# Residual layer, gated MLP and low-rank layers with per-batch adapters

A Trainium2 kernel in raw Bass, and a series of changes to it. Each change is traced through the code, then its result is given.

The kernel takes 2048 tokens in four blocks of 512 and carries each through a `head` (first layer) and a `mid` (gate, up, down and the factors of two low-rank layers); the first `head` runs alone, each of three rounds of a `Fori` runs a `mid` and the next block's `head`, and the last `mid` follows. SP streams 80 pieces of weights and adapter factors per block through the four slots of `raw`, counted on `raw_full`. The scalar engine rounds weights and activations to a high part (`whi`, `xhi`), the vector engine subtracts to get the low part (`wlo`, `xlo`), and `split_done` and `a_done` report both to the tensor engine. The tensor engine accumulates high and low products in the PSUM banks `acc` and `tps`, and `slot_done` hands the weight buffers back. Ahead of its `Fori`, SP also loads the constants `mask_sb`, `bias_sb` and `picks_in`, on `const_in` and `picks_landed`.

## The inputs

The reference program's inputs, by name, type and shape:

~~~text
x: float32 [8, 256, 1024]
itok_B_0_23: int32 [8]
itok_B_2_6: int32 [8]
itok_B_4_50: int32 [8]
itok_B_3_7: int32 [8]
L0_cond_W: float32 [1024, 1024]
L0_cond_b: float32 [1024]
L0_cond_lora_As: float32 [32, 1024, 16]
L0_cond_lora_Bs: float32 [32, 16, 1024]
L1_cond_W_gate: float32 [2752, 1024]
L1_cond_W_up: float32 [2752, 1024]
L1_cond_W_down: float32 [1024, 2752]
L1_cond_A_gate: float32 [1, 16, 16, 1024]
L1_cond_B_gate: float32 [1, 16, 2752, 16]
L1_cond_A_up: float32 [1, 16, 16, 1024]
L1_cond_B_up: float32 [1, 16, 2752, 16]
L1_cond_A_down: float32 [1, 16, 16, 2752]
L1_cond_B_down: float32 [1, 16, 1024, 16]
L2_cond_A: float32 [64, 1024, 16]
L2_cond_B: float32 [64, 16, 1024]
L3_cond_A: float32 [8, 1024, 16]
L3_cond_B: float32 [8, 16, 1024]
~~~

## The kernel

This version passes the check below. Parts that the changes do not touch are left out, as marked.

~~~python
from contextlib import ExitStack
import numpy as np
import concourse.bass as bass
from concourse import mybir
ALU = mybir.AluOpType
ACT = mybir.ActivationFunctionType
F32 = mybir.dt.float32
F32R = mybir.dt.float32r
I32 = mybir.dt.int32
P = 128
TOKENS, H, F, RANK = 2048, 1024, 2752, 16
BATCH = 256
TB = 512
NTB = TOKENS // TB
NB = TB // BATCH
KH = H // P
FULL = F // P
FT = FULL + 1
TAIL = F - FULL * P
GRP = 4 * RANK
SCALE0, SCALE1 = 2.0, 0.5
I_A0 = 0
I_L0 = 1
I_AG = I_L0 + KH
I_GU = I_AG + 1
I_LAST_UP = I_GU + 2 * FT - 1
I_DN = I_GU + 2 * FT
I_S2 = I_DN + 3 * KH
I_S3 = I_S2 + 1
NPIECE = I_S3 + 1
RAWS = 4
assert NPIECE % RAWS == 0 and TAIL * 2 == P
BCOL = KH * P
DCOL = BCOL + P
RAW = DCOL + NB * RANK
SPL = DCOL + P
UVCOL = 2 * P * NB
A2COL = UVCOL + NB * RANK
DN_TILES = (8, 8, 6)
LOADS = [0] * NPIECE
# ... lines 41 to 51 left out
SLOT_LOADS = [sum(LOADS[s::RAWS]) for s in range(RAWS)]
def landed(idx):
    return sum(LOADS[idx % RAWS:idx + 1:RAWS])
def wnum(idx):
    return idx - 1 if idx < I_AG else idx - 2 if idx <= I_LAST_UP else idx - 3
NW = wnum(I_S2)
PC_RAW = NPIECE // RAWS
PC_SPLIT = ((NW + 1) // 2, NW // 2)
N_A = 3 * KH
class At:
    def __init__(self, t, off=0):
        self.t, self.off = t, off
    def __call__(self, per_block, n):
        return self.t * per_block + (self.off * per_block + n)
FIRST_OUT = 3
FOLD_AT = (3, 6)
UV_AT = 4
HALVES = [slice(h * BCOL // 2, (h + 1) * BCOL // 2) for h in range(2)]
FIRST_K = 4
PICK_HI0, PICK_LO0, PICK_HI1, PICK_LO1, SUM1, V_HI, V_LO, NPICK = range(8)
def adapted_layers(nc, x, bias, idx, w0, wgu, wdn, a0, agu, b0, bg, bu, ad, bd, uf, vf, a2, s2, s3, masks,
                   picks, out):
    with ExitStack() as ctx:
        def sb(name, shape, dt):
            return ctx.enter_context(nc.sbuf_tensor(name, shape, dt))
        def sem(name):
            return ctx.enter_context(nc.semaphore(name))
# ... lines 79 to 89 left out
        fold_lo = sb("fold_lo", [P, P], F32R)
        pick = sb("pick", [P, NPICK, P], F32R)
        bx = sb("bx", [P, 2, BCOL], F32R)
        r0 = sb("r0", [P, TB], F32R)
        r1 = sb("r1", [P, TB], F32R)
        r2 = sb("r2", [P, TB], F32R)
        scratch = sb("scratch", [P, TB], F32)
        whi = sb("whi", [P, 2, SPL], F32R)
        wlo = sb("wlo", [P, 2, BCOL], F32R)
        raw = sb("raw", [P, RAWS, RAW], F32)
        bias_sb = sb("bias_sb", [P, KH], F32)
        mask_sb = sb("mask_sb", [P, 2], F32)
        idx_sb = sb("idx_sb", [1, NTB * 4 * NB], I32)
        acc = [ctx.enter_context(nc.psum_tensor(f"acc{i}", [P, TB], F32)) for i in range(4)]
        tps = [ctx.enter_context(nc.psum_tensor(f"tps{i}", [P, TB], F32)) for i in range(4)]
        T0, TD, TV = range(3)
        t_bank = [tps[0], tps[3], tps[3]]
        t_rows = [r0, r0, r2]
        GU, UV = range(2)
        pair_bank = [tps[0], tps[1]]
        pick_bank = [(tps[1], tps[2]), (tps[2], tps[3])]
        fold_bank = [tps[1], tps[2]]
        x4_bank = [tps[1], tps[2], tps[3]]
        idx_in = sem("idx_in")
        const_in = sem("const_in")
        picks_landed = sem("picks_landed")
        zeroed = sem("zeroed")
        x_full = [sem(f"x_full{k}") for k in range(KH)]
        raw_full = [sem(f"raw_full{s}") for s in range(RAWS)]
        first_in = [sem(f"first_in{h}") for h in range(2)]
        first_hi = sem("first_hi")
        first_split = sem("first_split")
        hi_done = sem("hi_done")
        split_done = [sem(f"split_done{s}") for s in range(RAWS)]
        slot_done = [sem(f"slot_done{s}") for s in range(2)]
        pick_done = sem("pick_done")
        last_up_done = sem("last_up_done")
        t_full = [sem(f"t_full{n}") for n in range(3)]
        h_ready = [sem(f"h_ready{n}") for n in range(3)]
        r_done = [sem(f"r_done{n}") for n in range(3)]
        gu_full = sem("gu_full")
        pair_hi_done = [sem(f"pair_hi_done{n}") for n in range(2)]
        pair_split = [sem(f"pair_split{n}") for n in range(2)]
        picked = [sem(f"picked{n}") for n in range(2)]
        rows_ready = [sem(f"rows_ready{n}") for n in range(2)]
        fold_sum = sem("fold_sum")
# ... lines 136 to 151 left out
        def of_batch(tile, j):
            return tile[GRP * j:GRP * (j + 1), BATCH * j:BATCH * (j + 1)]
        def pair_cols(tile, j, part):
            return tile[:, :, GRP * j:GRP * (j + 1)].rearrange("p k (t q) -> p t k q", t=2)[
                :, :, :, RANK * part:RANK * (part + 1)]
        def pair_raw(s, j):
            return raw[:, s, 2 * P * j:2 * P * (j + 1)].rearrange("p (t k r) -> p t k r", t=2, k=KH)
        def a2_cols(part):
            return ga[:].rearrange("p k (b q) -> p b k q", b=NB)[:, :, :, RANK * part:RANK * (part + 1)]
        def a2_raw(s):
            return raw[:, s, A2COL:A2COL + P * NB].rearrange("p (b k r) -> p b k r", b=NB, k=KH)
# ... lines 163 to 166 left out
        def _(sp):
            def load_piece(at, idx0, step, per_step, parts):
                s = idx0 % RAWS
                n = at(PC_RAW, idx0 // RAWS)
                if not (isinstance(n, int) and n == 0):
                    sp.wait_ge(split_done[s], n + step * (per_step // RAWS))
                for dst, src in parts:
                    sp.dma_start(dst(s), src).then_inc(raw_full[s], 16)
            def cols(a, b):
                return lambda s: raw[:, s, a:b]
            def rows(j, a, b):
                return lambda s: raw[GRP * j:GRP * (j + 1), s, a:b]
            def of(array, i):
                return array[bass.ds(i, 1)].rearrange("o p c -> (o p) c")
            def of2(array, i, k):
                return array[bass.ds(i, 1), bass.ds(k, 1)].rearrange("o q p c -> (o q p) c")
            def adapter(t, kind, top):
                return [sp.value_load(idx_sb[0:1, bass.ds(t * (4 * NB) + (NB * kind + j), 1)],
                                      min_val=0, max_val=top.shape[0] - 1) for j in range(NB)]
            def a0_piece(at, e0):
                load_piece(at, I_A0, 0, 0, [(cols(P * j, P * (j + 1)), of(a0, e0[j])) for j in range(NB)])
            def l0_piece(at, i, m, e0, weights=True):
                load_piece(at, I_L0 + m, i, RAWS,
                           ([(cols(0, BCOL), of(w0, i * RAWS + m))] if weights else [])
                           + [(rows(j, BCOL, DCOL), of2(b0, e0[j], i * RAWS + m)) for j in range(NB)])
            def gate_up(at, i, f0, e1, before=(True, True)):
                for h in range(2):
                    f = i * 2 + (f0 + h)
# ... lines 195 to 205 left out
            def mid(t, at):
                e1, e2, e3 = adapter(t, 1, agu), adapter(t, 2, uf), adapter(t, 3, vf)
                load_piece(at, I_AG, 0, 0, [(cols(2 * P * j, 2 * P * (j + 1)), of(agu, e1[j])) for j in range(NB)])
                gate_up(at, 0, 0, e1, (False, True))
                with sp.Fori(0, (FT - 4) // 2) as i:
                    gate_up(at, i, 2, e1)
                gate_up(at, 0, FT - 2, e1)
                load_piece(at, I_LAST_UP, 0, 0,
                           [(rows(j, BCOL, DCOL), of2(bu, e1[j], FT - 1)) for j in range(NB)]
                           + [(cols(DCOL + RANK * j, DCOL + RANK * (j + 1)), of2(ad, e1[j], FT - 2)) for j in range(NB)]
                           + [(cols(2 * P * j, 2 * P * j + P), of(uf, e2[j])) for j in range(NB)]
                           + [(cols(2 * P * j + P, 2 * P * j + 2 * P), of(vf, e3[j])) for j in range(NB)]
                           + [(cols(UVCOL + RANK * j, UVCOL + RANK * (j + 1)), of2(ad, e1[j], FT - 1))
                              for j in range(NB)]
                           + [(cols(A2COL + P * j, A2COL + P * (j + 1)), of(a2, e2[j])) for j in range(NB)])
                with sp.Fori(0, 2) as i:
                    for m in range(4):
                        for q in range(3):
                            w = DN_TILES[q] * P
                            c = sum(DN_TILES[:q]) * P
                            load_piece(at, I_DN + 3 * m + q, i, 3 * 4,
                                       [(cols(0, w), of(wdn, i * 4 + m)[:, c:c + w])]
                                       + ([(rows(j, w, w + P), of2(bd, e1[j], i * 4 + m)) for j in range(NB)]
                                          if q == 2 else []))
                load_piece(at, I_S2, 0, 0, [(rows(j, 0, BCOL), of(s2, e2[j])) for j in range(NB)])
                load_piece(at, I_S3, 0, 0, [(rows(j, 0, BCOL), of(s3, e3[j])) for j in range(NB)])
            sp.dma_start(idx_sb[:], idx).then_inc(idx_in, 16)
            for h in range(2):
                sp.dma_start(raw[:, I_L0, HALVES[h]], w0[0][:, HALVES[h]]).then_inc(first_in[h], 16)
                sp.dma_start(res[:, h, :], x[0, h]).then_inc(x_full[h], 16)
            sp.wait_ge(idx_in, 16)
            at = At(0)
            e0 = adapter(0, 0, a0)
            sp.dma_start(res[:, 2, :], x[0, 2]).then_inc(x_full[2], 16)
            a0_piece(at, e0)
            for k in range(3, KH):
                sp.dma_start(res[:, k, :], x[0, k]).then_inc(x_full[k], 16)
                if k == 4:
                    sp.dma_start(mask_sb[:], masks).then_inc(const_in, 16)
                    l0_piece(at, 0, 0, e0, weights=False)
            sp.dma_start(bias_sb[:], bias).then_inc(const_in, 16)
            for m in range(1, KH):
                l0_piece(at, 0, m, e0)
                if m == 2:
                    sp.dma_start(picks_in, picks).then_inc(picks_landed, 16)
            with sp.Fori(0, NTB - 1) as t:
                mid(t, At(t))
                e0 = adapter(t + 1, 0, a0)
                a0_piece(At(t, 1), e0)
                with sp.Fori(0, KH // RAWS) as i:
                    for m in range(RAWS):
                        l0_piece(At(t, 1), i, m, e0)
            mid(NTB - 1, At(NTB - 1))
        @block.scalar
        def _(act):
            def rounded(dst, src, scale=1.0):
                return nc.scalar.activation(dst, src, ACT.Copy, scale=scale)
# ... lines 263 to 274 left out
            def wait_raw(at, idx, i=0, per_step=0):
                s = idx % RAWS
                step = landed(idx + per_step) - landed(idx)
                act.wait_ge(raw_full[s], at(16 * SLOT_LOADS[s], 16 * landed(idx)) + i * (16 * step))
            def split_hi(at, idx, i=0, per_step=0, main=BCOL, up=True, before=False, last=True):
                s, w = idx % RAWS, wnum(idx)
                wait_raw(at, idx, i, per_step)
# ... lines 282 to 291 left out
            def rows_hi(at, n, sem_before, value):
                act.wait_ge(t_full[n], at(1, 1))
                if sem_before is not None:
                    act.wait_ge(sem_before, value)
                diagonal(scratch[:].bitcast(F32R), t_bank[n]).then_inc(h_ready[n], 1)
            def pair_rows_hi(at, n):
                if n == UV:
                    act.wait_ge(x_used, at(2 * KH, 2 * KH))
                else:
                    act.wait_ge(gu_full, at(1, 1))
                diagonal(r1, pair_bank[n]).then_inc(pair_hi_done[n], 1)
            def fold(at, h):
                act.wait_ge(fold_sum, at(2, h + 1))
                if h == 0:
                    rounded(fold_hi[:].rearrange("p (b g r) -> p b g r", b=NB, g=4), fold_src()
                            ).then_inc(fold_rounded, 1)
                else:
                    for j in range(NB):
                        p = slice(GRP * j, GRP * j + GRP // 2)
                        ins = rounded(pick[p, V_HI, :], fold_bank[1][p, 0:P])
                    ins.then_inc(fold_rounded, 1)
            def x_hi(src, k):
                rounded(xhi[:, k, :], src[:, k, :]).then_inc(a_hi, 1)
# ... lines 315 to 331 left out
            def a0_hi(at):
                wait_raw(at, I_A0)
                for j in range(NB):
                    ins = factor_hi(ax0[:, :, GRP * j:GRP * (j + 1)],
                                    raw[:, I_A0, P * j:P * (j + 1)].rearrange("p (k r) -> p k r", r=RANK), SCALE0)
                ins.then_inc(hi_done, 1)
            def last_rows(at, sem_before, value):
                rows_hi(at, TV, sem_before, value)
                act.wait_ge(picked[UV], at(1, 1))
                diagonal(r1, pick_bank[UV][0]).then_inc(rows_ready[UV], 1)
            def store(t, at, h):
                m = h - FIRST_OUT - 1
# ... lines 344 to 347 left out
            def start(at):
                for k in range(KH):
                    if k < 2:
                        act.wait_ge(first_in[k], 16)
                        rounded(whi[:, 0, HALVES[k]], raw[:, I_L0, HALVES[k]]).then_inc(first_hi, 1)
                    act.wait_ge(x_full[k], 16)
                    x_hi(res, k)
# ... lines 355 to 359 left out
            def head(at, prev=None):
                if not prev:
                    start(at)
                for k in range(KH if prev else 0):
                    act.wait_ge(x_full[k], at(16, 16))
                    act.wait_ge(x_used, prev[1](2 * KH, KH + k + 1))
                    x_hi(res, k)
                    if k == UV_AT:
                        pair_rows_hi(prev[1], UV)
                split_hi(at, I_L0 + 1)
                if prev:
                    rows_hi(at, T0, r_done[TD], prev[1](1, 1))
                else:
                    rows_hi(at, T0, None, 0)
                for m in range(KH):
                    if m == 1 and prev:
                        last_rows(prev[1], r_done[T0], at(1, 1))
                    if m and prev:
                        store(*prev, 2 * m - 2)
                        store(*prev, 2 * m - 1)
                    if m == KH - 2:
                        wait_raw(at, I_AG)
                        act.wait_ge(slot_done[1], at(PC_SPLIT[1], 3))
                        pair_hi(I_AG % RAWS, SCALE1).then_inc(hi_done, 1)
                        split_hi(at, I_GU)
                    elif m < KH - 2:
                        split_hi(at, I_L0 + m + 2)
            def mid(t, at, more):
                for k in range(KH):
                    act.wait_ge(x1_done, at(KH, k + 1))
                    act.wait_ge(x_used, at(2 * KH, k + 1))
                    x_hi(res, k)
                split_hi(at, I_GU + 1)
                pair_rows_hi(at, GU)
                act.wait_ge(picked[GU], at(1, 1))
                diagonal(r1, pick_bank[GU][0]).then_inc(rows_ready[GU], 1)
                diagonal(r2, pick_bank[GU][1]).then_inc(rows_ready[GU], 1)
                with act.Fori(0, (FT - 2) // 2) as i:
                    for f in range(2):
                        split_hi(at, I_GU + 2 * (f + 1), i, RAWS)
                        silu(at, f, i)
                        split_hi(at, I_GU + 2 * (f + 1) + 1, i, RAWS, before=True)
                        hidden_hi(at, f, i)
                f = FT - 2
                split_hi(at, I_GU + 2 * (f + 1))
                silu(at, f)
                split_hi(at, I_LAST_UP, main=0, before=True, last=False)
                act.wait_ge(gu_full, at(1, 1))
                s = I_LAST_UP % RAWS
                pair_hi(s, 1.0)
                rounded(a2_cols(0), a2_raw(s))
                factor_hi(ax0[:, 0, :].rearrange("p (b c) -> p b c", b=NB),
                          raw[:, s, UVCOL:UVCOL + NB * RANK].rearrange("p (b r) -> p b r", b=NB),
                          SCALE1).then_inc(hi_done, 1)
                split_hi(at, I_DN, up=False)
                hidden_hi(at, f)
                split_hi(at, I_DN + 1, up=False)
                silu(at, FT - 1)
                hidden_hi(at, FT - 1)
                for d in range(3 * KH):
                    m = d // 3
                    if more and d == 3 * KH - 1:
                        split_hi(At(at.t, at.off + 1), I_L0)
                    if d % 3 == 2:
                        act.wait_ge(x2_done, at(KH, m + 1))
                        x_hi(res2, m)
                        if more:
                            act.dma_start(res[:, m, :], x[bass.ds(t + 1, 1), m].rearrange("o p c -> (o p) c")
                                          ).then_inc(x_full[m], 16)
                    if d + 2 < 3 * KH:
                        q = (d + 2) % 3
                        split_hi(at, I_DN + d + 2, main=DN_TILES[q] * P, up=q == 2)
                    if d == 0:
                        rows_hi(at, TD, prod_done, at(FT, FT + 1))
                    if d in FOLD_AT:
                        fold(at, FOLD_AT.index(d))
                    if d == 3 * KH - 3:
                        for k in (I_S2, I_S3):
                            wait_raw(at, k)
                            rounded(bx[:, k - I_S2, :], raw[:, k % RAWS, 0:BCOL]).then_inc(hi_done, 1)
                    if more and d == 3 * KH - 3:
                        a0_hi(At(at.t, at.off + 1))
            act.sem_inc(out_done, 16)
            act.wait_ge(zeroed, 1)
            nc.scalar.activation(scratch[:, 0:1], r0[:, 0:1].bitcast(F32), ACT.Silu)
            head(At(0))
            act.wait_ge(picks_landed, 16)
            rounded(pick[:].rearrange("p n c -> p (n c)"), picks_in).then_inc(pick_done, 1)
            with act.Fori(0, NTB - 1) as t:
                mid(t, At(t), True)
                head(At(t, 1), (t, At(t)))
            t, at = NTB - 1, At(NTB - 1)
            mid(t, at, False)
            pair_rows_hi(at, UV)
            last_rows(at, r_done[TD], at(1, 1))
            for m in range(KH):
                store(t, at, m + FIRST_OUT + 1)
            act.wait_ge(out_done, 16 + 16 * KH * NTB)
        @block.vector
        def _(dve):
# ... lines 460 to 469 left out
            def up_rows(dst, src):
                return nc.vector.scalar_tensor_tensor(dst, dst.bitcast(F32), mask_sb[:, 1:2], src, ALU.mult, ALU.add)
            def split_lo(at, idx, i=0, per_step=0, main=BCOL, up=True, before=False, last=True):
                s, b = idx % RAWS, wnum(idx) % 2
                dve.wait_ge(hi_done, at(NPIECE, idx + 1) + i * per_step)
                if main:
                    ins = nc.vector.tensor_tensor(wlo[:, b, 0:main], raw[:, s, 0:main],
                                                  whi[:, b, 0:main].bitcast(F32), ALU.subtract)
                if up:
                    c = slice(main or BCOL, (main or BCOL) + P)
                    ins = up_rows(whi[:, b, c], raw[:, s, c])
                if before:
                    ins = factor_lo(whi[:, b, DCOL:SPL].rearrange("p (b c) -> p b c", b=NB),
                                    raw[:, s, DCOL:RAW].rearrange("p (b r) -> p b r", b=NB), SCALE1)
                if last:
                    ins.then_inc(split_done[s], 1)
            def rows_lo(at, n):
                dve.wait_ge(h_ready[n], at(1, 1))
                if n == TV:
                    dve.wait_ge(picked[UV], at(1, 1))
                for j in range(NB):
                    ins = nc.vector.scalar_tensor_tensor(of_batch(t_rows[n], j), of_batch(scratch, j),
                                                         mask_sb[GRP * j:GRP * (j + 1), 0:1],
                                                         of_batch(t_bank[n], j), ALU.mult, ALU.add)
                ins.then_inc(r_done[n], 1)
            def pair_rows_lo(at, n):
                dve.wait_ge(pair_hi_done[n], at(1, 1))
                for j in range(NB):
                    ins = nc.vector.tensor_tensor(of_batch(r2, j), of_batch(pair_bank[n], j),
                                                  of_batch(r1, j).bitcast(F32), ALU.subtract)
                ins.then_inc(pair_split[n], 1)
            def fold(at, h):
                dve.wait_ge(fold_rounded, at(2, h + 1))
                if h == 0:
                    def four(tile):
                        return tile[:].rearrange("p (b g r) -> p b g r", b=NB, g=4)
                    nc.vector.tensor_tensor(four(fold_lo), fold_src(), four(fold_hi).bitcast(F32), ALU.subtract
                                            ).then_inc(fold_split, 1)
                else:
                    for j in range(NB):
                        p = slice(GRP * j, GRP * j + GRP // 2)
                        ins = nc.vector.tensor_tensor(pick[p, V_LO, :], fold_bank[1][p, 0:P],
                                                      pick[p, V_HI, :].bitcast(F32), ALU.subtract)
                    ins.then_inc(fold_split, 1)
            def x_lo(at, src, layer, k):
                dve.wait_ge(a_hi, at(N_A, layer * KH + k + 1))
                nc.vector.tensor_tensor(xlo[:, k, :], src[:, k, :], xhi[:, k, :].bitcast(F32),
                                        ALU.subtract).then_inc(a_done, 1)
            def product(at, f, i=0):
                dve.wait_ge(silu_done, at(FT, f + 1) + i * 2)
                if f == FT - 1:
                    nc.vector.tensor_tensor(acc[2][0:TAIL, :], scratch[0:TAIL, :], acc[2][TAIL:P, :],
                                            ALU.mult).then_inc(prod_done, 1)
                else:
                    w = wnum(I_GU + 2 * f + 1)
                    dve.wait_ge(slot_done[1], at(PC_SPLIT[1], w // 2 + 1) + i * 2)
                    up = acc[2 * (f % 2) + 1][:]
                    nc.vector.tensor_tensor(up, scratch[:], up, ALU.mult).then_inc(prod_done, 1)
            def hidden_lo(at, f, i=0):
                dve.wait_ge(act_hi, at(FT, f + 1) + i * 2)
                if f < FULL:
                    k = slice(f, f + 1) if isinstance(i, int) else bass.ds(i * 2 + f, 1)
# ... lines 532 to 535 left out
                else:
                    nc.vector.tensor_tensor(tail[TAIL:P, :], acc[2][0:TAIL, :], tail[0:TAIL, :].bitcast(F32),
                                            ALU.subtract).then_inc(act_done, 1)
            def a0_lo(at):
                dve.wait_ge(hi_done, at(NPIECE, I_A0 + 1))
                for j in range(NB):
                    ins = factor_lo(ax0[:, :, GRP * j:GRP * (j + 1)],
                                    raw[:, I_A0, P * j:P * (j + 1)].rearrange("p (k r) -> p k r", r=RANK), SCALE0)
                ins.then_inc(split_done[I_A0], 1)
            def x4_chunk(at, h):
                m = h - FIRST_OUT
                if 0 <= m < KH:
                    dve.wait_ge(x4_sum, at(KH, m + 1))
                    y = res2[:, m, :]
                    nc.vector.tensor_tensor(y, x4_bank[m % 3][:], y, ALU.add).then_inc(x4_done, 1)
            def x1_chunk(at, m):
                dve.wait_ge(slot_done[m % 2], at(PC_SPLIT[m % 2], m // 2 + 1))
                y = res[:, m, :]
                nc.vector.scalar_tensor_tensor(y, acc[m % 4][:], bias_sb[:, m:m + 1], y,
                                               ALU.add, ALU.add).then_inc(x1_done, 1)
            def start(at):
                for k in range(KH):
                    if k < 2:
                        dve.wait_ge(first_hi, k + 1)
                        nc.vector.tensor_tensor(wlo[:, 0, HALVES[k]], raw[:, I_L0, HALVES[k]],
                                                whi[:, 0, HALVES[k]].bitcast(F32), ALU.subtract
                                                ).then_inc(first_split, 1)
                    x_lo(at, res, 0, k)
                    if k == FIRST_K - 1:
                        a0_lo(at)
                dve.wait_ge(const_in, 32)
                split_lo(at, I_L0, main=0)
            def head(at, prev=None):
                if not prev:
                    start(at)
                for k in range(KH if prev else 0):
                    x_lo(at, res, 0, k)
                    if k == UV_AT:
                        pair_rows_lo(prev, UV)
                split_lo(at, I_L0 + 1)
                rows_lo(at, T0)
                for m in range(KH):
                    if m == 1 and prev:
                        rows_lo(prev, TV)
                    if m and prev:
                        x4_chunk(prev, 2 * m - 2)
                        x4_chunk(prev, 2 * m - 1)
                    if m < KH - 1:
                        x1_chunk(at, m)
                    if m == KH - 2:
                        dve.wait_ge(hi_done, at(NPIECE, I_AG + 1))
                        pair_lo(I_AG % RAWS, SCALE1).then_inc(split_done[I_AG % RAWS], 1)
                        split_lo(at, I_GU)
                    elif m < KH - 2:
                        split_lo(at, I_L0 + m + 2)
            def mid(at, more):
                for k in range(KH):
                    if k == KH - 1:
                        x1_chunk(at, k)
                    x_lo(at, res, 1, k)
                split_lo(at, I_GU + 1)
                pair_rows_lo(at, GU)
                with dve.Fori(0, (FT - 2) // 2) as i:
                    for f in range(2):
                        split_lo(at, I_GU + 2 * (f + 1), i, RAWS)
                        product(at, f, i)
                        split_lo(at, I_GU + 2 * (f + 1) + 1, i, RAWS, before=True)
                        hidden_lo(at, f, i)
                f = FT - 2
                split_lo(at, I_GU + 2 * (f + 1))
                product(at, f)
                split_lo(at, I_LAST_UP, main=0, before=True, last=False)
                s = I_LAST_UP % RAWS
                pair_lo(s, 1.0)
                nc.vector.tensor_tensor(a2_cols(1), a2_raw(s), a2_cols(0).bitcast(F32), ALU.subtract)
                factor_lo(ax0[:, 0, :].rearrange("p (b c) -> p b c", b=NB),
                          raw[:, s, UVCOL:UVCOL + NB * RANK].rearrange("p (b r) -> p b r", b=NB),
                          SCALE1).then_inc(split_done[s], 1)
                split_lo(at, I_DN, up=False)
                hidden_lo(at, f)
                split_lo(at, I_DN + 1, up=False)
                product(at, FT - 1)
                hidden_lo(at, FT - 1)
                dve.wait_ge(out_done, at(16 * KH, 16))
                for d in range(3 * KH):
                    m = d // 3
                    if d % 3 == 2:
                        w = wnum(I_DN + d)
                        dve.wait_ge(slot_done[w % 2], at(PC_SPLIT[w % 2], w // 2 + 1))
                        nc.vector.tensor_tensor(res2[:, m, :], acc[m % 4][:], res[:, m, :], ALU.add).then_inc(x2_done, 1)
                        if more and m == KH - 1:
                            split_lo(At(at.t, at.off + 1), I_L0)
                        x_lo(at, res2, 2, m)
                    if d + 2 < 3 * KH:
                        q = (d + 2) % 3
                        split_lo(at, I_DN + d + 2, main=DN_TILES[q] * P, up=q == 2)
                    if d == 0:
                        rows_lo(at, TD)
                    if d in FOLD_AT:
                        fold(at, FOLD_AT.index(d))
                    if d == 3 * KH - 3:
                        for k in (I_S2, I_S3):
                            dve.wait_ge(hi_done, at(NPIECE, k + 1))
                            up_rows(bx[:, k - I_S2, :], raw[:, k % RAWS, 0:BCOL]).then_inc(split_done[k % RAWS], 1)
                    if more and d == 3 * KH - 3:
                        a0_lo(At(at.t, at.off + 1))
            for n, r in enumerate((r0, r1, r2)):
                nc.vector.memset(r[:].bitcast(F32), 0.0).then_inc(zeroed, 1)
            dve.wait_ge(zeroed, 3)
            dve.sem_inc(prod_done, 1)
            head(At(0))
            with dve.Fori(0, NTB - 1) as t:
                mid(At(t), True)
                head(At(t, 1), At(t))
            at = At(NTB - 1)
            mid(at, False)
            pair_rows_lo(at, UV)
            rows_lo(at, TV)
            for m in range(KH):
                x4_chunk(at, m + FIRST_OUT)
        @block.tensor
        def _(pe):
            def mm(dst, stationary, moving, start, stop):
                return pe.matmul(dst, stationary, moving, start=start, stop=stop)
            def wait_piece(at, idx, i=0, per_step=0):
                s = idx % RAWS
                pe.wait_ge(split_done[s], at(PC_RAW, idx // RAWS + 1) + i * (per_step // RAWS))
            def thrice(dst, b, j, hi, lo, start):
                c = slice(j * P, (j + 1) * P)
# ... lines 665 to 667 left out
            def width(dst, b, chunks=range(KH), last=False):
                for k in chunks:
                    ins = thrice(dst, b, k, xhi[:, k, :], xlo[:, k, :], k == 0)
                    if last:
                        ins.then_inc(x_used, 1)
            def factor_chunk(at, layer, bank, factor, k):
                pe.wait_ge(a_done, at(N_A, layer * KH + k + 1))
                mm(bank[:], factor[:, k, :], xhi[:, k, :], k == 0, False)
                return mm(bank[:], factor[:, k, :], xlo[:, k, :], False, k == KH - 1)
            def pick_rows(at, n):
                pe.wait_ge(pair_split[n], at(1, 1))
                a, b = pick_bank[n]
                if n == UV:
                    pe.wait_ge(fold_split, at(2, 2))
                    mm(b[:], pick[:, V_HI, :], r1[:], True, False)
                    mm(b[:], pick[:, V_HI, :], r2[:], False, False)
                    mm(b[:], pick[:, V_LO, :], r1[:], False, True).then_inc(t_full[TV], 1)
                mm(a[:], pick[:, PICK_HI0, :], r1[:], True, False)
                ins = mm(a[:], pick[:, PICK_LO0, :], r2[:], False, True)
                if n == GU:
                    mm(b[:], pick[:, PICK_HI1, :], r1[:], True, False)
                    ins = mm(b[:], pick[:, PICK_LO1, :], r2[:], False, True)
                ins.then_inc(picked[n], 1)
            def fold(at, h):
                if h == 0:
                    dst = fold_bank[0][:, 0:NB * RANK]
                    for k in range(KH):
                        for part in range(2):
                            ins = mm(dst, axp[:, k, :], ga[:, k, :].rearrange("p (b q) -> p b q", b=NB)[
                                :, :, RANK * part:RANK * (part + 1)], k == 0 and part == 0, k == KH - 1 and part == 1)
                else:
                    dst = fold_bank[1][:, 0:P]
                    pe.wait_ge(fold_split, at(2, 1))
                    mm(dst, fold_hi[:], pick[:, SUM1, :], True, False)
                    ins = mm(dst, fold_lo[:], pick[:, SUM1, :], False, True)
                ins.then_inc(fold_sum, 1)
            def hidden_down(at, f, stationary, i=0):
                pe.wait_ge(act_done, at(FT, f + 1) + i * 2)
                if f < FULL:
                    k = slice(f, f + 1) if isinstance(i, int) else bass.ds(i * 2 + f, 1)
                    mm(t_bank[TD][:], stationary, acthi[:, k, :].rearrange("p o n -> p (o n)"), f == 0, False)
                    return mm(t_bank[TD][:], stationary, actlo[:, k, :].rearrange("p o n -> p (o n)"), False, False)
                return mm(t_bank[TD][:], stationary, tail[:], False, True)
            def first_gate_up(at):
                gate, up = acc[0][:], acc[1][:]
                pe.wait_ge(x1_done, at(KH, 6))
                wait_piece(at, I_AG)
                todo = [(k, n) for k in range(KH) for n in range(3)]
# ... lines 716 to 731 left out
                width(up, 1, range(0, 3))
                pe.wait_ge(rows_ready[GU], at(2, 1))
                mm(gate, whi[:, 0, BCOL:DCOL], r1[:], False, True).then_inc(slot_done[0], 1)
                width(up, 1, range(3, KH))
                pe.wait_ge(rows_ready[GU], at(2, 2))
                mm(up, whi[:, 1, BCOL:DCOL], r2[:], False, True).then_inc(slot_done[1], 1)
            def gate_up(at, h, i, f0, first=False, before=True):
                f = f0 + h
                g = I_GU + 2 * f
                gate, up = acc[2 * (f % 2)][:], acc[2 * (f % 2) + 1][:]
                if first:
                    pe.wait_ge(x1_done, at(KH, KH))
                else:
                    pe.wait_ge(act_done, at(FT, f - 1) + i * 2)
                wait_piece(at, g, i, RAWS)
                width(gate, 0)
                mm(gate, whi[:, 0, BCOL:DCOL], r1[:], False, f < FT - 1).then_inc(slot_done[0], 1)
                wait_piece(at, g + 1, i, RAWS)
                if f < FT - 1:
                    width(up, 1)
                    ins = mm(up, whi[:, 1, BCOL:DCOL], r2[:], False, True)
                else:
                    mm(gate, whi[:, 1, BCOL:DCOL], r2[:], False, True).then_inc(last_up_done, 1)
                if before:
                    ins = hidden_down(at, f - 1, whi[:, 1, DCOL:SPL], i)
                if f < FT - 1:
                    ins.then_inc(slot_done[1], 1)
            def x4_chunk(at, h):
                m = h - FIRST_OUT
                if not 0 <= m < KH:
                    return
                if m == 0:
                    pe.wait_ge(rows_ready[UV], at(1, 1))
                    pe.wait_ge(r_done[TV], at(1, 1))
                if m >= 3:
                    pe.wait_ge(x4_done, at(KH, m - 2))
                mm(x4_bank[m % 3][:], bx[:, 0, m * P:(m + 1) * P], r1[:], True, False)
                mm(x4_bank[m % 3][:], bx[:, 1, m * P:(m + 1) * P], r2[:], False, True).then_inc(x4_sum, 1)
            def head(at, prev=None):
                first = [(k, n) for k in range(KH) for n in range(3)]
                def first_mm():
                    k, n = first.pop(0)
                    c = slice(k * P, (k + 1) * P)
                    mm(acc[0][:], (wlo if n == 2 else whi)[:, 0, c], (xlo if n == 1 else xhi)[:, k, :],
                       k == 0 and n == 0, False)
                if prev:
                    wait_piece(at, I_L0)
                else:
                    for k in range(FIRST_K):
                        pe.wait_ge(first_split, k // 2 + 1)
                        pe.wait_ge(a_done, k + 1)
                        for _ in range(3):
                            first_mm()
                    pe.wait_ge(first_split, 2)
                wait_piece(at, I_A0)
                for k in range(KH):
                    ins = factor_chunk(at, 0, t_bank[T0], ax0, k)
                    if k == KH - 1:
                        ins.then_inc(t_full[T0], 1)
                    for _ in range(2 if prev else k // FIRST_K):
                        first_mm()
                if prev:
                    pick_rows(prev, UV)
                while first:
                    first_mm()
                for m in range(KH):
                    if m >= 4:
                        pe.wait_ge(x1_done, at(KH, m - 3))
                    if m:
                        wait_piece(at, I_L0 + m)
                        for half in range(2):
                            if prev:
                                x4_chunk(prev, 2 * (m - 1) + half)
                            width(acc[m % 4][:], m % 2, range(4 * half, 4 * half + 4), m == KH - 1)
                    else:
                        if not prev:
                            wait_piece(at, I_L0)
                        pe.wait_ge(r_done[T0], at(1, 1))
                    mm(acc[m % 4][:], whi[:, m % 2, BCOL:DCOL], r0[:], False, True).then_inc(slot_done[m % 2], 1)
                if prev:
                    pe.wait_ge(x4_done, prev(KH, KH))
            def mid(at):
                first_gate_up(at)
                gate_up(at, 1, 0, 0, first=True)
                with pe.Fori(0, (FT - 4) // 2) as i:
                    for h in range(2):
                        gate_up(at, h, i, 2)
                gate_up(at, 0, 0, FT - 2)
                gate_up(at, 1, 0, FT - 2)
                for m in range(KH):
                    dst = acc[m % 4][:]
                    if m >= 4:
                        pe.wait_ge(x2_done, at(KH, m - 3))
                    else:
                        pe.wait_ge(act_done, at(FT, FT - 1 + m // 2))
                    for q, tiles in enumerate(DN_TILES):
                        k = I_DN + 3 * m + q
                        b = wnum(k) % 2
                        if 3 * m + q in FOLD_AT:
                            fold(at, FOLD_AT.index(3 * m + q))
                        wait_piece(at, k)
                        for j in range(tiles):
                            f = sum(DN_TILES[:q]) + j
                            if f < FULL:
                                ins = thrice(dst, b, j, acthi[:, f, :], actlo[:, f, :], f == 0)
                            else:
                                mm(dst, whi[:, b, j * P:(j + 1) * P], tail[:], False, False)
                                mm(dst, wlo[:, b, j * P:(j + 1) * P], tail[:], False, False)
                        if q == 2:
                            if m == 0:
                                pe.wait_ge(r_done[TD], at(1, 1))
                            ins = mm(dst, whi[:, b, tiles * P:(tiles + 1) * P], r0[:], False, True)
                        ins.then_inc(slot_done[b], 1)
                        if m == 0 and q == 0:
                            hidden_down(at, FT - 1, ax0[:, 0, :]).then_inc(t_full[TD], 1)
                for k in range(KH):
                    factor_chunk(at, 2, pair_bank[UV], axp, k).then_inc(x_used, 1)
            head(At(0))
            pe.wait_ge(pick_done, 1)
            with pe.Fori(0, NTB - 1) as t:
                mid(At(t))
# ... lines 853 to 858 left out
def kernel(**inputs):
# ... lines 860 to 862 left out
    def chunks(w):
        n, k, m = w.shape
        return w.reshape(n, k // P, P, m).transpose(0, 2, 1, 3).reshape(n, P, k // P * m)
    def four(w):
        return np.concatenate([w] * 4, axis=1)
    def tiles(w):
        n, r, c = w.shape
        return w.reshape(n, r, c // P, P).transpose(0, 2, 1, 3)
# ... lines 871 to 919 left out
    for name, v in zip(names, given):
        v = np.ascontiguousarray(v)
        arrays[f"in_{name}"] = v
        args.append(nc.dram_tensor(f"in_{name}", v.shape, mybir.dt.from_np(v.dtype), kind="ExternalInput").ap())
    out = nc.dram_tensor("out_y", (NTB, KH, P, TB), F32, kind="ExternalOutput").ap()
# ... lines 925 to 928 left out
~~~

## The check

Each version is built for the chip and then run in the instruction-level simulator with its race detector on. The run must end, and the outputs must be finite and agree with the reference within bounds. A version can fail by a data race (a PSUM bank conflict among them), a semaphore race, a deadlock, NaN or inf, wrong values, a read of memory that it has not written, or a refusal by the build. The simulator fills memory that was never written with NaN and refuses most reads of bytes that still belong to an earlier tile.

## Change 1, to the kernel above

~~~diff
--- before.py
+++ after.py
@@ -112,7 +112,6 @@
         x4_bank = [tps[1], tps[2], tps[3]]
         idx_in = sem("idx_in")
         const_in = sem("const_in")
-        picks_landed = sem("picks_landed")
         zeroed = sem("zeroed")
         x_full = [sem(f"x_full{k}") for k in range(KH)]
         raw_full = [sem(f"raw_full{s}") for s in range(RAWS)]
@@ -247,7 +246,7 @@
             for m in range(1, KH):
                 l0_piece(at, 0, m, e0)
                 if m == 2:
-                    sp.dma_start(picks_in, picks).then_inc(picks_landed, 16)
+                    sp.dma_start(picks_in, picks).then_inc(const_in, 16)
             with sp.Fori(0, NTB - 1) as t:
                 mid(t, At(t))
                 e0 = adapter(t + 1, 0, a0)
@@ -443,7 +442,7 @@
             act.wait_ge(zeroed, 1)
             nc.scalar.activation(scratch[:, 0:1], r0[:, 0:1].bitcast(F32), ACT.Silu)
             head(At(0))
-            act.wait_ge(picks_landed, 16)
+            act.wait_ge(const_in, 48)
             rounded(pick[:].rearrange("p n c -> p (n c)"), picks_in).then_inc(pick_done, 1)
             with act.Fori(0, NTB - 1) as t:
                 mid(t, At(t), True)
@@ -563,7 +562,7 @@
                     x_lo(at, res, 0, k)
                     if k == FIRST_K - 1:
                         a0_lo(at)
-                dve.wait_ge(const_in, 32)
+                dve.wait_ge(const_in, 48)
                 split_lo(at, I_L0, main=0)
             def head(at, prev=None):
                 if not prev:
~~~

The change drops the `picks_landed` semaphore, counts the `picks_in` DMA on `const_in`, and makes the scalar and vector engines wait for 48 on `const_in`. Two things are to be checked: whether SP can issue the `picks_in` DMA without needing anything that the vector engine does after its wait in `start`, and whether 48 on `const_in` stands for all three transfers landed.

SP issues `sp.dma_start(picks_in, picks)` at `m == 2`, after pieces 0 to 3. In `load_piece` the wait on `split_done[s]` is skipped where `idx0 // RAWS` is 0, which holds for pieces 0, 1, 2 and 3. The only wait ahead of the picks DMA is `sp.wait_ge(idx_in, 16)`. The first piece that needs `split_lo(at, I_L0, main=0)` is piece 5, with `split_done[1]` at 1, and SP comes to it later. The vector engine's wait therefore closes no circle.

Three DMAs now name `const_in`, those into `mask_sb`, `bias_sb` and `picks_in`. Each runs once, outside the `Fori`, and adds 16, so the sum is 48 and is reached only when all three have given their full count.

Both waits ask for 48, so no wait remains at 16 or 32, which a mixture of unfinished transfers could fill. The scalar engine's `rounded` reads `picks_in` behind its wait. The vector engine reads `mask_sb` in `split_lo` and `bias_sb` in `x1_chunk` behind its own.

Verdict: it passes the check.

Result: the version passed the check.

## Change 2, on top of change 1

~~~diff
--- before.py
+++ after.py
@@ -642,6 +642,8 @@
                 nc.vector.memset(r[:].bitcast(F32), 0.0).then_inc(zeroed, 1)
             dve.wait_ge(zeroed, 3)
             dve.sem_inc(prod_done, 1)
+            dve.wait_ge(const_in, 32)
+            a0_lo(At(0))
             head(At(0))
             with dve.Fori(0, NTB - 1) as t:
                 mid(At(t), True)
@@ -676,17 +678,16 @@
             def pick_rows(at, n):
                 pe.wait_ge(pair_split[n], at(1, 1))
                 a, b = pick_bank[n]
-                if n == UV:
+                mm(a[:], pick[:, PICK_HI0, :], r1[:], True, False)
+                mm(a[:], pick[:, PICK_LO0, :], r2[:], False, True)
+                if n == GU:
+                    mm(b[:], pick[:, PICK_HI1, :], r1[:], True, False)
+                    mm(b[:], pick[:, PICK_LO1, :], r2[:], False, True).then_inc(picked[GU], 1)
+                else:
                     pe.wait_ge(fold_split, at(2, 2))
                     mm(b[:], pick[:, V_HI, :], r1[:], True, False)
                     mm(b[:], pick[:, V_HI, :], r2[:], False, False)
-                    mm(b[:], pick[:, V_LO, :], r1[:], False, True).then_inc(t_full[TV], 1)
-                mm(a[:], pick[:, PICK_HI0, :], r1[:], True, False)
-                ins = mm(a[:], pick[:, PICK_LO0, :], r2[:], False, True)
-                if n == GU:
-                    mm(b[:], pick[:, PICK_HI1, :], r1[:], True, False)
-                    ins = mm(b[:], pick[:, PICK_LO1, :], r2[:], False, True)
-                ins.then_inc(picked[n], 1)
+                    mm(b[:], pick[:, V_LO, :], r1[:], False, True).then_inc(picked[UV], 1)
             def fold(at, h):
                 if h == 0:
                     dst = fold_bank[0][:, 0:NB * RANK]
~~~

The change adds a wait for `const_in` at 32 and an extra `a0_lo(At(0))` before the vector engine's first `head`, and reorders `pick_rows` so its UV branch ends by incrementing `picked[UV]`. Two things are to be checked: whether `t_full[TV]` still reaches the value `rows_hi` waits for, and whether `split_done[I_A0]` still counts each piece of its slot once.

`rows_hi` waits for `t_full[n]` at `at(1, 1)`. In the version it starts from, the `V_LO` matmul of `pick_rows` is the one printed place that raises `t_full[TV]`; it now raises `picked[UV]`. `t_full[TV]` stays 0, and `last_rows` would stop there, but only in the second `head`.

`a0_lo` ends with `.then_inc(split_done[I_A0], 1)`, and `start` still calls it at `k == FIRST_K - 1`. Piece 0 is counted twice. The first call's 1 already lets SP load piece 4 into slot 0 of `raw`, which the second call has yet to read.

Both calls hand `ax0[:, :, GRP * j:GRP * (j + 1)]` to `factor_lo` as destination. The second waits for `hi_done` at 1, which the first call has already waited for. Between them the vector engine waits only for `first_hi` and `a_hi`, raised by the scalar engine; the last of its own work it waited for is the memsets, at `dve.wait_ge(zeroed, 3)`. The second write of `ax0` is unordered against the first: a data race, present in program order whatever SP's speed.

Verdict: it fails with a data race.

Result: the version failed with a data race.

~~~text
RaceCondition: Single-core race (core 0)
WRITE(ax0) without proper synchronization with prior op WRITE(ax0) which is DVE instruction #4, but this WRITE is only synchronized with DVE instructions through #3.
Prior Instruction I-2304 : DVE TensorScalarPtr wait:S[hi_done]>=1 out=[dt.float32r@ax0_set+48:[[1024, 128], [128, 8], [1, 16]]] in=[dt.float32@raw_set:[[4736, 128], [1, 128]], 2, dt.float32@ax0_set:[[1024, 128], [128, 8], [1, 16]]] op0=AluOpType.mult reverse0=False op1=AluOpType.subtract reverse1=False apply_transpose=False is_tensor_scalar_addr=False is_scalar_tensor_tensor=True is_tensor_tensor_scan=False negate_second_output=False 
[cut]
~~~

## Change 3, to the kernel above

~~~diff
--- before.py
+++ after.py
@@ -563,7 +563,7 @@
                     x_lo(at, res, 0, k)
                     if k == FIRST_K - 1:
                         a0_lo(at)
-                dve.wait_ge(const_in, 32)
+                dve.wait_ge(const_in, 48)
                 split_lo(at, I_L0, main=0)
             def head(at, prev=None):
                 if not prev:
~~~

The change raises the vector engine's wait on `const_in` in `start` from 32 to 48 and leaves every increment as it was. Two things are to be checked: whether the DMAs that increment `const_in` bring it to 48, and whether `mask_sb` and `bias_sb` have both landed when `split_lo` and the later `x1_chunk` read them.

In the SP block two DMAs name `const_in`: the one into `mask_sb` at `k == 4` and the one into `bias_sb`. Each runs once and adds 16. The picks DMA counts on `picks_landed`. The sum is 32, and the vector engine now asks for 48.

At 32 both transfers have given their full count, so `mask_sb` and `bias_sb` hold their data. The reads in `split_lo` and `x1_chunk` stand behind the wait and are never reached.

The wait is in front of `split_lo(at, I_L0, main=0)`, which would take `split_done[1]` from 0 to 1. The tensor engine comes to `wait_piece(at, I_L0)` at `m` 0 of its first `head` and needs that 1, so `slot_done[0]` and `slot_done[1]` stay 0. The scalar engine cannot leave its `head`, where `act.wait_ge(slot_done[1], at(PC_SPLIT[1], 3))` needs 3. SP has loaded piece 4 and needs `split_done[1]` at 1 for piece 5. Nothing left to run adds to `const_in`, so the circle is closed in a deadlock.

Verdict: it deadlocks.

Result: the version deadlocked.

~~~text
DeadlockException: Deadlock detected!
simulate(): machine quiescent with 6 timeline(s) still parked — deadlock:
  The program has branches, so an instruction said to be still to come may never run.
  Core 0: DVE is stuck at I-2326 (EventSemaphore, just before kernel.py:471): const_in (Sem101) is 32 and must be >= 48. Everything found on this core that adds to it has run; SP I-103 (DMACopy, kernel.py:246) is the last in program order.
  Core 0: PL is stuck at I-5822 (EventSemaphore): barrier_Pool_Activation_PE_DVE_SP_gather (Sem96) is 0 and must be >= 4. ACT I-5813 (Drain, just after kernel.py:346) would add 1, but comes 430 instructions after I-1364, where ACT is stuck; 3 more instructions would add to it.
[cut]
~~~

## Change 4, on top of change 1

~~~diff
--- before.py
+++ after.py
@@ -484,8 +484,6 @@
                     ins.then_inc(split_done[s], 1)
             def rows_lo(at, n):
                 dve.wait_ge(h_ready[n], at(1, 1))
-                if n == TV:
-                    dve.wait_ge(picked[UV], at(1, 1))
                 for j in range(NB):
                     ins = nc.vector.scalar_tensor_tensor(of_batch(t_rows[n], j), of_batch(scratch, j),
                                                          mask_sb[GRP * j:GRP * (j + 1), 0:1],
@@ -787,7 +785,7 @@
                     ins = factor_chunk(at, 0, t_bank[T0], ax0, k)
                     if k == KH - 1:
                         ins.then_inc(t_full[T0], 1)
-                    for _ in range(2 if prev else k // FIRST_K):
+                    for _ in range(2 if prev else k % 2):
                         first_mm()
                 if prev:
                     pick_rows(prev, UV)
~~~

The change removes the wait on `picked[UV]` from `rows_lo` and, in the first `head`, issues the interleaved `first_mm` calls at odd `k` instead of from `FIRST_K` on. Two things are to be checked: whether each `first_mm` reads `xhi` and `xlo` chunks already covered by a wait on `a_done`, and whether `pick_rows` has finished reading `r2` before `rows_lo` writes it.

The `FIRST_K` loop takes 12 entries from `first`, chunks 0 to 3, and its last `pe.wait_ge(a_done, k + 1)` asks for 4. The next entry is (4, 0), which reads `xhi[:, 4, :]`. In the following loop `factor_chunk` waits for `a_done` at `k + 1`, and with `k % 2` the first call comes at `k` 1, where that is 2. Chunk 4 is reported by `a_done` at 5. `wait_piece(at, I_A0)` asks for `a0_lo`, which the vector engine runs before its `x_lo` of chunk 4, and `first_split` speaks of weights only. The scalar engine's call of `a0_hi` is among the lines left out; taken in the vector engine's order, it too comes before chunk 4. The matmul into `acc[0]` reads chunk 4 of `xhi` unordered against the scalar engine's write: a data race. The call at `k` 3 reads `xlo[:, 4, :]`, which the vector engine writes after `a0_lo`, and is unordered on the printed lines alone.

`rows_lo(prev, TV)` writes `r2` behind `h_ready[TV]`, which follows `t_full[TV]` from the `V_LO` matmul. `pick_rows` still has `mm(a[:], pick[:, PICK_LO0, :], r2[:], False, True)` to run after that matmul. In a later `head`, `x1_chunk(at, 0)` comes first and waits for `slot_done[0]`, which the tensor engine raises after `pick_rows`, so the write is still ordered there. After the `Fori` no such wait stands ahead of `rows_lo(at, TV)`, and its write is unordered too. The `xhi` read comes earlier, in `head(At(0))`.

Verdict: it fails with a data race.

Result: the version failed with a data race.

~~~text
RaceCondition: Single-core race (core 0)
READ(xhi) without proper synchronization with prior op WRITE(xhi) which is Activation instruction #10, but this READ is only synchronized with Activation instructions through #9.
Prior Instruction I-1348 : ACT Activation wait:S[x_full4]>=16 out=[dt.float32r@xhi_set+2048:[[4096, 128], [1, 512]]] in=[dt.float32@res_set+2048:[[4096, 128], [1, 512]], 0, 1, 0] func=ActivationFunctionType.Copy  update:S[a_hi]++1
Current Instruction I-3179 :  PE Matmult out=[dt.float32@acc0_set:[[512, 128], [1, 512]]] in=[dt.float32r@xhi_set+2048:[[4096, 128], [1, 512]], dt.float32r@whi_set+512:[[2560, 128], [1, 128]]] start_tensor_calc=False stop_tensor_calc=False tile_size=(128, 128) tile_position=(0, 0) 
~~~

## Change 5, on top of change 1

~~~diff
--- before.py
+++ after.py
@@ -767,27 +767,20 @@
                 mm(x4_bank[m % 3][:], bx[:, 0, m * P:(m + 1) * P], r1[:], True, False)
                 mm(x4_bank[m % 3][:], bx[:, 1, m * P:(m + 1) * P], r2[:], False, True).then_inc(x4_sum, 1)
             def head(at, prev=None):
+                wait_piece(at, I_A0)
                 first = [(k, n) for k in range(KH) for n in range(3)]
                 def first_mm():
                     k, n = first.pop(0)
                     c = slice(k * P, (k + 1) * P)
                     mm(acc[0][:], (wlo if n == 2 else whi)[:, 0, c], (xlo if n == 1 else xhi)[:, k, :],
                        k == 0 and n == 0, False)
-                if prev:
-                    wait_piece(at, I_L0)
-                else:
-                    for k in range(FIRST_K):
-                        pe.wait_ge(first_split, k // 2 + 1)
-                        pe.wait_ge(a_done, k + 1)
-                        for _ in range(3):
-                            first_mm()
-                    pe.wait_ge(first_split, 2)
-                wait_piece(at, I_A0)
                 for k in range(KH):
                     ins = factor_chunk(at, 0, t_bank[T0], ax0, k)
                     if k == KH - 1:
                         ins.then_inc(t_full[T0], 1)
-                    for _ in range(2 if prev else k // FIRST_K):
+                    if k == FIRST_K:
+                        wait_piece(at, I_L0)
+                    if k >= FIRST_K:
                         first_mm()
                 if prev:
                     pick_rows(prev, UV)
@@ -803,8 +796,6 @@
                                 x4_chunk(prev, 2 * (m - 1) + half)
                             width(acc[m % 4][:], m % 2, range(4 * half, 4 * half + 4), m == KH - 1)
                     else:
-                        if not prev:
-                            wait_piece(at, I_L0)
                         pe.wait_ge(r_done[T0], at(1, 1))
                     mm(acc[m % 4][:], whi[:, m % 2, BCOL:DCOL], r0[:], False, True).then_inc(slot_done[m % 2], 1)
                 if prev:
~~~

The change makes the tensor engine's `head` wait for `I_A0` first, drops its `first_split` waits, and starts `first_mm` at `FIRST_K` behind one `wait_piece(at, I_L0)`. Two things are to be checked: whether that wait covers both halves of `whi` and `wlo` and the earlier reads of `acc[0]`, and whether the other engines reach `I_A0` and `I_L0` without needing later tensor work.

The first `first_mm` now comes at `k == FIRST_K`, behind `wait_piece(at, I_L0)`. In the first `head`, `split_lo(at, I_L0, main=0)` takes `split_done[1]` to 1. Before it the vector engine has waited for `first_hi` at 1 and 2, the two halves of `whi`, and has issued both halves of `wlo`. The Trainium skill's "PSUM — Partial Sum Buffer" calls that engine's queue strict FIFO, and `split_lo` itself reports a piece on its last instruction. In later blocks this split follows the `res2` add of `m` 7, hence also that of `m` 4, the last read of `acc[0]`. `a_done` at 5 covers chunks 0 to 4, and the four calls in the loop read chunks 0 and 1. `factor_chunk` now writes `tps[0]` behind the `I_A0` wait; on the vector engine `a0_lo` comes after `pair_rows_lo(at, GU)`, the last read of that bank.

`a0_lo` precedes the split of `I_L0` on the vector engine: at `k` 3 inside `start`, and at `d` 21 against 23 in `mid`. In `start` the waits are for `first_hi`, `a_hi`, `hi_done` and `const_in`, raised by the scalar engine and SP's DMAs; SP issues pieces 0 to 3 and the picks without a `split_done` wait. In `mid` the tensor work waited for belongs to that `mid` or to the `head` before it, which the tensor engine issues before its next `head`.

Verdict: it passes the check.

Result: the version passed the check.

## Change 6, to the kernel above

~~~diff
--- before.py
+++ after.py
@@ -111,7 +111,8 @@
         fold_bank = [tps[1], tps[2]]
         x4_bank = [tps[1], tps[2], tps[3]]
         idx_in = sem("idx_in")
-        const_in = sem("const_in")
+        bias_in = sem("bias_in")
+        masks_in = sem("masks_in")
         picks_landed = sem("picks_landed")
         zeroed = sem("zeroed")
         x_full = [sem(f"x_full{k}") for k in range(KH)]
@@ -241,9 +242,9 @@
             for k in range(3, KH):
                 sp.dma_start(res[:, k, :], x[0, k]).then_inc(x_full[k], 16)
                 if k == 4:
-                    sp.dma_start(mask_sb[:], masks).then_inc(const_in, 16)
+                    sp.dma_start(mask_sb[:], masks).then_inc(masks_in, 16)
                     l0_piece(at, 0, 0, e0, weights=False)
-            sp.dma_start(bias_sb[:], bias).then_inc(const_in, 16)
+            sp.dma_start(bias_sb[:], bias).then_inc(bias_in, 16)
             for m in range(1, KH):
                 l0_piece(at, 0, m, e0)
                 if m == 2:
@@ -563,7 +564,7 @@
                     x_lo(at, res, 0, k)
                     if k == FIRST_K - 1:
                         a0_lo(at)
-                dve.wait_ge(const_in, 32)
+                dve.wait_ge(masks_in, 16)
                 split_lo(at, I_L0, main=0)
             def head(at, prev=None):
                 if not prev:
@@ -574,6 +575,8 @@
                         pair_rows_lo(prev, UV)
                 split_lo(at, I_L0 + 1)
                 rows_lo(at, T0)
+                if not prev:
+                    dve.wait_ge(bias_in, 16)
                 for m in range(KH):
                     if m == 1 and prev:
                         rows_lo(prev, TV)
~~~

The change splits `const_in` into `masks_in` and `bias_in`, waits for `masks_in` in `start`, and waits for `bias_in` after `rows_lo` in the first `head`. Two things are to be checked: whether every read of `bias_sb` comes after the wait on `bias_in`, and whether every read of `mask_sb` comes after the wait on `masks_in`.

`bias_sb` is read in one printed place, `bias_sb[:, m:m + 1]` in `x1_chunk`. The vector engine calls `x1_chunk` in the loop over `m` in `head` and once in `mid`. `dve.wait_ge(bias_in, 16)` stands between `rows_lo(at, T0)` and that loop in the first `head`, so it precedes every call. One DMA raises `bias_in`, by 16, so 16 is its full count. The buffer is loaded once, and later blocks need no further wait.

In the printed lines `mask_sb` is read by `up_rows` and `rows_lo`. The earliest of these is `up_rows` in `split_lo(at, I_L0, main=0)`, directly behind `dve.wait_ge(masks_in, 16)`, and again a single DMA supplies the 16.

Both waits can be met. SP issues the mask DMA at `k == 4` and the bias DMA before piece 2. Up to there it has loaded only pieces 0 and 1, for which `load_piece` waits on nothing because `idx0 // RAWS` is 0. All three printed uses of `const_in` are replaced, and `picks_landed` is untouched.

Verdict: it passes the check.

Result: the version passed the check.

## Change 7, on top of change 6

~~~diff
--- before.py
+++ after.py
@@ -575,8 +575,6 @@
                         pair_rows_lo(prev, UV)
                 split_lo(at, I_L0 + 1)
                 rows_lo(at, T0)
-                if not prev:
-                    dve.wait_ge(bias_in, 16)
                 for m in range(KH):
                     if m == 1 and prev:
                         rows_lo(prev, TV)
~~~

The change removes the vector engine's wait on `bias_in` from the first `head`; the DMA into `bias_sb` still increments that semaphore. Two things are to be checked: whether some remaining wait orders the `bias_sb` DMA before `x1_chunk` reads it, and whether the wait on `masks_in` still covers every read of `mask_sb`.

SP issues the DMA into `bias_sb`, 128 partitions, ahead of `l0_piece(at, 0, m, e0)` for `m` 1. That is piece 2, whose `w0` load fills all 128 partitions of slot 2 and counts on `raw_full[2]`. With 128 as the outer size, each of these DMAs runs on all 16 DMA engines. The Trainium skill's "DMA: Bandwidth & Descriptors" states that a semaphore increment lands only after every earlier write from that DMA engine. The full count of the `w0` load, 16 engines out of 16, therefore stands for the bias data too.

The scalar engine's `split_hi(at, I_L0 + 1)` waits for that piece in `wait_raw`. The vector engine's `split_lo(at, I_L0 + 1)` waits for `hi_done` at 3, the count for piece 2, and precedes the first `x1_chunk` in its program. The bias is ordered before its reads.

`mask_sb` is first read by `up_rows` in `split_lo(at, I_L0, main=0)`. `dve.wait_ge(masks_in, 16)` still stands directly before it, and `rows_lo` and the later `up_rows` follow it. One DMA supplies the 16.

Verdict: it passes the check.

Result: the version passed the check.
